# A change to a kernel

A Trainium2 kernel in raw Bass. Each change is traced through the code before it is run; then its result is given, and at the end why.

## The inputs

The reference program's inputs, by name, type and shape:

~~~text
x: float32 [12500, 32]
src: int32 [400000]
dst: int32 [400000]
edge_attr_16: float32 [400000, 16]
edge_attr_32: float32 [400000, 32]
L0_gnn_w1a: float32 [48, 96]
L0_gnn_b1a: float32 [96]
L0_gnn_w1b: float32 [96, 96]
L0_gnn_b1b: float32 [96]
L0_gnn_w2a: float32 [128, 48]
L0_gnn_b2a: float32 [48]
L0_gnn_w2b: float32 [48, 32]
L0_gnn_b2b: float32 [32]
L1_gnn_eps: float32 [1]
~~~

## The kernel

This version passes the check below. Parts that the changes do not touch are left out, as marked.

~~~python
from collections import namedtuple
from contextlib import ExitStack
import concourse.bass as bass
from concourse import mybir
P = 128
WINDOW = 48
WINDOW_SHARE_BITS = 16
WINDOW_SHARE = -(-(1 << WINDOW_SHARE_BITS) // WINDOW)
TILES = 5
CHUNK = TILES * P
SLOTS = 5
ROW_PAD = SLOTS
# ... lines 13 to 24 left out
Pick = namedtuple("Pick", "slot tile row place")
# ... lines 26 to 30 left out
BATCH_SLOTS = ((0, 1), (2, 3), (4,))
# ... lines 32 to 35 left out
def odd(turn):
    return turn.offset % 2
# ... lines 38 to 46 left out
def since(homes, n):
    count = len(homes)
    for back in range(1, count + 1):
        if homes[(n - back) % count] == homes[n]:
            return back
def gnn_kernel(nc, x, src_cols, src_picks, dst_cols, dst_rows, edge16, edge32, w1a, b1a, w1b_t, b1b,
               w2a, b2a, w2b, b2b, eps, out):
    N, D = x.shape
    EDGE_ROWS = edge16.shape[1]
    D_EDGE = EDGE_ROWS // TILES
    PICK_ROW = P - D
    CHUNKS = edge16.shape[0]
    H1 = b1a.shape[0]
    H2 = b2a.shape[0]
    NP = 125
    BLOCKS = N // NP
    ITERS = CHUNKS // SLOTS
    SUMS = H1 + 1
    H2C = H2 + 1
    R_PAD = 64
    PSUM_COLS = 512
    LN_BLOCKS = 20
    LN_STEPS = BLOCKS // LN_BLOCKS
    GROUP = P // D
    GROUPS = BLOCKS // GROUP
    STEP_GROUPS = LN_BLOCKS // GROUP
    ROW_SLOTS = 4
    BATCH = 4
    BATCHES = BLOCKS // BATCH
    PAIRS = BATCH // 2
    AHEAD = 3
    PIECES = BLOCKS // PIECE
    HIGH_BITS = 12
    SUMMANDS = 2 * D + 2
    OUT_PARTS = 5
    LATE_ENDS = (20, 40, 60, 80, 92, 100)
    PLACES = ITERS * PICK_ROWS
    SUM_COLS = max(N + 2 * WINDOW, P * BLOCKS)
    WIDES = 3
    SPLIT_ROWS = (slice(0, 112), slice(112, NP))
    assert ITERS == NP and 2 * D <= SUMS
    assert NP * BLOCKS == N and ITERS * SLOTS == CHUNKS and LN_BLOCKS * LN_STEPS == BLOCKS
# ... lines 89 to 94 stand in the diff
    projected_rows = nc.dram_tensor("projected_rows", [N, H1], F32, kind="Internal").ap()
    hidden_rows = nc.dram_tensor("hidden_rows", [N, D], F32, kind="Internal").ap()
    base_rows = nc.dram_tensor("base_rows", [ITERS, ROW_PAD], I32, kind="Internal").ap()
    base_line = nc.dram_tensor("base_line", [ITERS, SLOTS], F32, kind="Internal").ap()
    owner_rows = nc.dram_tensor("owner_rows", [ITERS, PICK_ROWS, P], F32, kind="Internal").ap()
    assert ROW_PAD == SLOTS
    far_rows = nc.dram_tensor("far_rows", [ITERS, ROW_PAD], I32, kind="Internal").ap()
    with ExitStack() as ctx:
        def sb(name, shape, dt=F32, scope=None):
            return (scope or ctx).enter_context(nc.sbuf_tensor(name, shape, dt))
        def sem(name):
            return ctx.enter_context(nc.semaphore(name))
        nodes = sb("nodes", [P, BLOCKS, D])
        hidden = sb("hidden", [P, BLOCKS, D])
        part_high = sb("part_high", [P, BLOCKS * D], F32R)
        part_low = sb("part_low", [P, BLOCKS * D], F32R)
        stats = sb("stats", [P, 4, BLOCKS])
        sums = sb("sums", [P, SUM_COLS])
        w_edge = sb("w_edge", [P, TILES, H1])
        w1b_ext_t = sb("w1b_ext_t", [P, SUMS])
        w2a_low = sb("w2a_low", [P, H2])
        w_mean = sb("w_mean", [P, P])
        w_out = sb("w_out", [P, GROUP, D])
        bias_self = sb("bias_self", [P, H2])
        eps_col = sb("eps_col", [P, 1])
        one_eps = sb("one_eps", [P, 1])
        ln_eps = sb("ln_eps", [P, 1])
        zero_col = sb("zero_col", [P, 1])
        ident = sb("ident", [P, P])
        window_i = sb("window_i", [P, WINDOW], I32)
        window_f = sb("window_f", [P, WINDOW])
        piece_i = sb("piece_i", [P, PIECES], I32)
        minus_piece = sb("minus_piece", [P, PIECES])
        sources = sb("sources", [P, CHUNKS, TILES], I32)
        destinations = sb("destinations", [P, CHUNKS, TILES], I32)
        offsets = destinations[:, :, :].bitcast(F32)
        places = sb("places", [P, ITERS, PICK_ROWS])
        low = sb("low", [P, SLOTS])
        high = sb("high", [P, SLOTS])
        low_i = sb("low_i", [P, ROW_PAD], I32)
        far_i = sb("far_i", [P, ROW_PAD], I32)
        far_n = sb("far_n", [P, ROW_PAD], I32)
# ... lines 137 to 158 left out
        bank = [ctx.enter_context(nc.psum_tensor(f"bank{k}", [P, PSUM_COLS], F32)) for k in range(8)]
# ... lines 160 to 183 left out
        SCRATCH_ROWS = SCRATCH_EDGES + SLOTS * CHUNK
        SCRATCH = SCRATCH_ROWS + 5 * PLACES
        assert SCRATCH <= SUM_COLS
        sources_by_iter = sources[:, :, :].rearrange("p (i k) t -> p i k t", k=SLOTS)
        by_iter = sums[:, SCRATCH_EDGES:SCRATCH_ROWS].bitcast(I32).rearrange("p (s e) -> p s e", e=CHUNK)
        def carve(n):
            first = SCRATCH_ROWS + n * PLACES
            return sums[:, first:first + PLACES]
# ... lines 192 to 194 left out
        FIRST_CODES = 4
        def move_rows(engine, to, of, done):
            for rows in SPLIT_ROWS:
                engine.dma_start(to(rows), of(rows)).then_inc(done, 16)
        ROWS_MOVED = 16 * len(SPLIT_ROWS)
        def rows_of_batch(picks, b):
            rows = [pick.row for pick in picks if pick.slot in BATCH_SLOTS[b]]
            return slice(min(rows), max(rows) + 1)
# ... lines 203 to 213 left out
        def centre(dve, step, s, blocks_of=ln_blocks):
            b = blocks_of(step)
            mean, total = stats[0:NP, 0, b], stats[0:NP, 1, b]
            nc.vector.tensor_reduce(total, nodes[0:NP, b, :], AX.X, ALU.add).then_inc(s["totals"], 1)
            dve.wait_ge(s["totals"], step + 1)
            nc.vector.tensor_scalar(mean, total, 1.0 / D, None, ALU.mult).then_inc(s["averaged"], 1)
# ... lines 220 to 222 left out
        def add_squares(dve, squares, step, s, blocks_of=ln_blocks):
            dve.wait_ge(s["squared"], step + 1)
            b = blocks_of(step)
            nc.vector.tensor_reduce(stats[0:NP, 1, b], squares[0:NP, 0:b.stop - b.start, :], AX.X,
                                    ALU.add).then_inc(s["spreads"], 1)
# ... lines 228 to 251 left out
        def segments(blocks):
            for j in range(PIECES):
                piece = piece_blocks(j)
                first, last = max(piece.start, blocks.start), min(piece.stop, blocks.stop)
                if first < last:
                    yield j, slice(first - piece.start, last - piece.start), slice(first - blocks.start, last - blocks.start)
# ... lines 258 to 269 left out
        def subtract_high(engine, blocks, high, p):
            for j, of_piece, of_step in segments(blocks):
                whole_blocks = slice(blocks.start + of_step.start, blocks.start + of_step.stop)
                last = engine.tensor_tensor(piece_of(part_low, j)[:, :, of_piece].rearrange("p f b -> p b f"),
# ... lines 274 to 283 left out
        def gathered_rows(k, row):
            flat = gathered[k][:, :, :].rearrange("p t n -> p (t n)")[:, 0:TILES * row]
            return flat.rearrange("p (t n) -> p t n", n=row)
# ... lines 287 to 290 left out
        def borrowed_steps(flat, s):
            return flat[:, s * LN_BLOCKS * D:(s + 1) * LN_BLOCKS * D].rearrange("p (b f) -> p b f", f=D)
        def prepare(scope):
# ... lines 294 to 337 left out
            def copy_projected(copy, on, g, done):
# ... lines 339 to 341 left out
                copy(projected[0:NP, g % ROW_SLOTS, :, :],
                     bank[2 + g % 2][0:NP, 0:GROUP * H1].rearrange("p (j n) -> p j n", n=H1)).then_inc(done, 1)
            with nc.Block() as block:
                @block.sync
                def _(sp):
                    def load_nodes(step):
                        move_rows(sp, lambda rows: nodes[rows, ln_blocks(step), :],
                                  lambda rows: x_view[rows, ln_blocks(step), :], x_in[step])
# ... lines 350 to 361 left out
                    for g in range(GROUPS):
                        done, count = moved(g)
                        sp.wait_ge(done, count)
                        move_rows(sp, lambda rows: projected_view[rows, g * GROUP:(g + 1) * GROUP, :],
                                  lambda rows: projected[rows, g % ROW_SLOTS, :, :], rows_out[g % ROW_SLOTS])
                        if g % STEP_GROUPS == 2:
                            k = g // STEP_GROUPS
                            move_rows(sp, lambda rows: by_iter[rows, k, :], lambda rows: dst_rows[rows, k, :], rows_in)
                        if g == TURN_CODES_AFTER + 1:
                            sp.wait_ge(codes_copied, 2)
                            move_rows(sp, lambda rows: owner_rows[rows, :, :], lambda rows: owner_in[rows, :, :],
# ... lines 373 to 376 left out
                def _(act):
                    def copy_turned(g):
# ... lines 379 to 381 left out
                        nc.scalar.copy(hidden_t[:, g % 2, 0:NP], bank[g % 2][:, 0:NP]).then_inc(turned_copied, 1)
                    def copy_self(g):
                        act.wait_ge(self_products, g + 1)
                        nc.scalar.copy(self_part[0:NP, g * GROUP:(g + 1) * GROUP, :],
                                       bank[4 + g % 2][0:NP, 0:GROUP * H2].rearrange("p (j n) -> p j n", n=H2)
# ... lines 387 to 399 left out
                    for step in range(LN_STEPS):
                        ahead = step + LEAD
                        for n, g in enumerate(groups_of(step)):
# ... lines 403 to 413 left out
                            if g == TURN_CODES_AFTER:
                                act.wait_ge(codes_turned, 2)
                                nc.scalar.copy(owner_in[0:ITERS, 0:FIRST_CODES, :].rearrange("p r e -> p (r e)"),
                                               bank[6][0:ITERS, 0:FIRST_CODES * P]).then_inc(codes_copied, 1)
                                nc.scalar.copy(owner_in[0:ITERS, FIRST_CODES:PICK_ROWS, :].rearrange("p r e -> p (r e)"),
                                               bank[7][0:ITERS, 0:(PICK_ROWS - FIRST_CODES) * P]
# ... lines 420 to 427 left out
                def _(pool):
# ... lines 429 to 437 left out
                    nc.gpsimd.iota(window_i[:, :], pattern=[[1, WINDOW]], base=0,
# ... lines 439 to 455 left out
                def _(pe):
                    pe.wait_ge(ident_ready, 1)
                    def turn(g):
# ... lines 459 to 461 left out
                        nc.tensor.transpose(bank[g % 2][:, 0:NP],
# ... lines 463 to 465 left out
                    for g in range(GROUPS):
# ... lines 467 to 474 left out
                        nc.tensor.matmul(bank[2 + g % 2][0:NP, 0:GROUP * H1], hidden_t[:, g % 2, 0:NP],
# ... lines 476 to 479 left out
                        nc.tensor.matmul(bank[4 + g % 2][0:NP, 0:GROUP * H2], hidden_t[:, g % 2, 0:NP],
                                         w_self[:, :, :].rearrange("p j n -> p (j n)"), start=True,
                                         stop=True).then_inc(self_products, 1)
                        if g == TURN_CODES_AFTER - 1:
                            pe.wait_ge(codes_ready, 1)
                            for pick in sorted(PICK_TABLE, key=lambda pick: pick.row):
                                first = pick.row < FIRST_CODES
                                to = bank[6] if first else bank[7]
                                column = (pick.row if first else pick.row - FIRST_CODES) * P
                                turn_codes = nc.tensor.transpose(to[0:ITERS, column:column + P],
                                                                 codes[:, :, pick.place], ident[:, :])
                                if pick.row in (FIRST_CODES - 1, PICK_ROWS - 1):
                                    turn_codes.then_inc(codes_turned, 1)
                @block.vector
                def _(dve):
# ... lines 495 to 501 left out
                    def divide():
                        dve.wait_ge(division, 2)
                        nc.vector.tensor_scalar(whole, picked_source, 1.0 / BLOCKS, 0.5 / BLOCKS - 0.5, ALU.mult,
                                                ALU.add).then_inc(division, 1)
                        dve.wait_ge(division, 3)
                        nc.vector.scalar_tensor_tensor(out=rest, in0=whole, scalar=float(-BLOCKS), in1=picked_source,
                                                       op0=ALU.mult, op1=ALU.add).then_inc(division, 1)
                    def correct():
# ... lines 510 to 512 left out
                        nc.vector.scalar_tensor_tensor(out=block_of, in0=carry, scalar=float(-BLOCKS), in1=rest,
                                                       op0=ALU.mult, op1=ALU.add).then_inc(division, 1)
                    def encode():
                        dve.wait_ge(division, 6)
                        nc.vector.tensor_tensor(rest, whole, carry, ALU.add).then_inc(division, 1)
# ... lines 518 to 526 left out
                        nc.vector.scalar_tensor_tensor(out=whole.bitcast(F32), in0=rest, scalar=float(PIECES),
                                                       in1=picked_source, op0=ALU.mult, op1=ALU.add
                                                       ).then_inc(codes_ready, 1)
                    def place():
                        nc.vector.scalar_tensor_tensor(out=places[:, :, :].rearrange("p i r -> p (i r)"),
                                                       in0=picked_source, scalar=float(-PIECE), in1=block_of,
                                                       op0=ALU.mult, op1=ALU.add).then_inc(places_ready, 1)
# ... lines 534 to 573 left out
        def sum_near_windows(layer, scope):
            width, row, table = (SUMS, H1, projected_rows) if layer == 0 else (2 * D, D, hidden_rows)
# ... lines 576 to 578 left out
            added = sem(f"added{layer}")
            indexed = sem(f"indexed{layer}")
            laid_out = sem(f"laid_out{layer}")
            rectified = sem(f"rectified{layer}")
# ... lines 583 to 587 left out
            ROUND = sum(PICKS)
# ... lines 589 to 607 left out
            if layer:
                turned = sem("turned2")
                joined = sem("joined")
                stored = sem("stored")
                rows_masked = sem("rows_masked")
                rows_split = sem("rows_split")
                joined_high = sem("joined_high")
                hidden_read = sem("hidden_read")
                message_parts = sb("message_parts", [P, SLOTS, TILES, SUMMANDS], F32R, scope=scope)
                onehot_r = sb("onehot_r", [P, SLOTS, TILES, WINDOW], F32R, scope=scope)
            owner_hot = sb(f"owner_hot{layer}", [P, PIECES * PICKS[1] * P], F32R, scope=scope)
            hot_cols, placed_cols = SLOTS * TILES * WINDOW, 2 * PITCH * D
            if layer == 0:
                hidden_flat = hidden[:, :, :].rearrange("p b f -> p (b f)")
                flat = hidden_flat[:, 0:hot_cols + placed_cols]
                base_all = hidden_flat[:, hot_cols + placed_cols:hot_cols + placed_cols + CHUNKS]
                onehots = flat[:, 0:hot_cols].rearrange("p (k t w) -> p k t w", k=SLOTS, w=WINDOW)
                onehot = [onehots[:, k, :, :] for k in range(SLOTS)]
                placed_flat = flat[:, hot_cols:hot_cols + placed_cols]
            else:
                onehot = [onehot_r[:, k, :, :] for k in range(SLOTS)]
                placed_flat = hidden[:, :, :].rearrange("p b f -> p (b f)")[:, 0:placed_cols]
            owner_homes = [owner_in] if layer == 0 else [owner_in, hidden[:, :, :].rearrange("p b f -> p (b f)")[
                :, placed_cols:placed_cols + PICK_ROWS * P].rearrange("p (r e) -> p r e", e=P)]
            def owners_of(turn):
                return owner_homes[odd(turn) if layer else 0]
            def wait_for_owners(act, turn):
                if layer == 0:
                    act.wait_ge(owners_in[0][0], 16 * number(turn) + 16)
                else:
                    act.wait_ge(owners_in[1][odd(turn)], 16 * (turn.half + turn.offset // 2) + 16)
            placed_halves = placed_flat.rearrange("p (s f b) -> p s f b", s=2, f=D)
            placed_rows = [placed_halves[:, half, :, :] for half in range(2)]
            def batch_hot(b, parity):
                first = PIECES * P * sum(pick.slot < BATCH_SLOTS[b][0] for pick in picks[1])
                rows = rows_of_batch(picks[parity], b)
                return owner_hot[0:NP, first:first + PIECES * P * (rows.stop - rows.start)]
            def pick_hot(pick, j, parity):
                b = BATCH_OF_SLOT[pick.slot]
                hots = batch_hot(b, parity).rearrange("p (j s e) -> p j s e", j=PIECES, e=P)
                return hots[:, j, pick.row - rows_of_batch(picks[parity], b).start, :]
            if layer == 0:
                LOOK, SELECT = 3, 3
                edge_home = [k % 3 for k in range(SLOTS)]
                pick_home = [5 + n % 2 for n in range(ROUND)]
                wide_home = [0, 1, 2, 0, 1] * 2
            else:
                LOOK, SELECT = 2, 1
                pick_home = [0, 1, 2, 5, 6, 7, 0, 1, 2, 5, 6, 7, 2, 5]
            window_banks = (3, 4)
            summands = width if layer == 0 else SUMMANDS
            def summand(k, t):
# ... lines 660 to 665 stand in the diff
            piece_order = [PIECES - 1, *range(PIECES - 1)]
            products_of_a_pick = [(j, part) for j in piece_order for part in (part_high, part_low)]
            def picks_of(k, turn):
                return [n for n, pick in enumerate(picks[odd(turn)]) if pick.slot == k]
            def tiles_in(k, parity):
                return TILES - sum(pick.slot == k for pick in picks[parity])
            def picks_before(turn):
                return before(turn, *PICKS)
            def chunks_before(turn):
                return before(turn, SLOTS, SLOTS)
            def place_in_round(n, turn):
                return n + (PICKS[0] if odd(turn) else 0)
            def out_blocks(part):
                return slice(part * BLOCKS // OUT_PARTS, (part + 1) * BLOCKS // OUT_PARTS)
            def picks_ahead(k, turn):
                if layer == 0:
                    return sum(pick.slot < k - 1 for pick in picks[odd(turn)]) - (k == 0)
                return sum(pick.slot < k for pick in picks[odd(turn)])
            def at(turn, k):
                return step_on(turn, k // SLOTS), k % SLOTS
            def count_ahead(engine, half):
                for rate in sorted({2 * SLOTS, sum(PICKS)}):
                    for count in range(4 * rate):
                        engine.lower_val(half * rate + count)
            FIRST, BEFORE_LAST, LAST = Turn(0, 0), Turn(0, ITERS - 2), Turn(0, ITERS - 1)
            HALVES = (ITERS - 1) // 2
            with nc.Block(no_gpsimd_drain=True) as block:
                @block.sync
                def _(sp):
                    def exchange_bounds():
                        sp.wait_ge(bounds_ready, 2)
                        sp.dma_start(base_line, low[0:ITERS, :]).then_inc(bounds_out, 16)
                        sp.dma_start(base_rows, low_i[0:ITERS, :]).then_inc(bounds_out, 16)
                        sp.dma_start(far_rows, far_n[0:ITERS, :]).then_inc(bounds_out, 16)
                        sp.wait_ge(bounds_out, 48)
                        sp.dma_start(base_all[:, :], base_line.rearrange("i s -> (i s)").partition_broadcast(P)
                                     ).then_inc(bounds_in, 16)
                        sp.dma_start(bases[:, :], base_rows.rearrange("i s -> (i s)").unsqueeze(0)
                                     ).then_inc(bounds_in, 16)
                        sp.dma_start(fars[:, :], far_rows.rearrange("i s -> (i s)").unsqueeze(0)
                                     ).then_inc(bounds_in, 16)
                    if layer == 0:
                        sp.dma_start(edges[0:EDGE_ROWS, slots_of(0), 0:P],
                                     edge16[0:SLOTS, :, :].rearrange("k d e -> d k e")).then_inc(edge_in, 16)
                    else:
                        sp.dma_start(edges[:, slots_of(0), :],
                                     edge32[0:SLOTS, :, :, :].rearrange("k p t d -> p k (t d)")).then_inc(edge_in, 16)
                    if layer == 0:
                        sp.wait_ge(owners_out, ROWS_MOVED)
                        load_owners(0, owner_in, owners_in[0][0])
                    else:
                        sp.wait_ge(hidden_read, 1)
                        load_owners(1, owners_of(Turn(0, 1)), owners_in[1][1])
                    if layer == 0:
                        sp.dma_start(destinations[:, :, :], dst_cols).then_inc(destinations_in, 16)
                        exchange_bounds()
                        sp.dma_start(eps_col[:, :], eps.partition_broadcast(P)).then_inc(late_weights_in, 16)
                        sp.dma_start(bias_self[:, :], b2a.partition_broadcast(P)).then_inc(late_weights_in, 16)
                        for j in range(2):
                            sp.dma_start(w_out[j * R_PAD:j * R_PAD + H2, j, :], w2b).then_inc(late_weights_in, 16)
                            sp.dma_start(w_out[j * R_PAD + H2:j * R_PAD + H2C, j, :],
                                         b2b.unsqueeze(0)).then_inc(late_weights_in, 16)
                    if layer == 0:
                        with sp.Fori(0, ITERS - 1) as i:
                            sp.wait_ge(squares_up, NBATCHES * i + NBATCHES)
                            load_owners(i + 1, owner_in, owners_in[0][0])
                    else:
                        def load_second_next(turn):
                            i = number(turn)
                            sp.wait_ge(squares_up, NBATCHES * i + NBATCHES)
                            load_owners(i + 2, owners_of(turn), owners_in[1][odd(turn)])
                        with sp.Fori(0, HALVES - 1) as half:
                            load_second_next(Turn(half, 0))
                            load_second_next(Turn(half, 1))
                        load_second_next(Turn(0, ITERS - 3))
                    if layer:
                        for part in range(OUT_PARTS):
                            sp.wait_ge(joined, (part + 1) * BATCHES // OUT_PARTS)
                            move_rows(sp, lambda rows: out_view[rows, out_blocks(part), :],
                                      lambda rows: nodes[rows, out_blocks(part), :], stored)
                        sp.wait_ge(stored, ROWS_MOVED * OUT_PARTS)
# ... lines 747 to 753 stand in the diff
                            pool.wait_ge(pieces_summed, picks_before(turn) + (ROUND + picks_ahead(k, turn)))
                        pool.sem_inc(opened, 1)
                        for t in range(tiles_in(k, odd(turn))):
                            if t == tiles_in(k, odd(turn)) // 2 and not first:
                                pool.wait_ge(halves_summed, picks_before(turn) + (picks_ahead(k, turn) + 1))
                                pool.sem_inc(opened, 1)
                            pool.indirect_dma_start(
                                gathered_rows(k, row)[:, t, :], None, table,
                                bass.IndirectOffsetOnAxis(ap=index(k, odd(turn))[:, t:t + 1], axis=0)
                            ).then_inc(gather_in[k], 16)
                    for k in range(SLOTS):
                        gathers(k, FIRST, first=True)
                    with pool.Fori(0, HALVES) as half:
                        count_ahead(pool, half)
                        for offset in (1, 2):
                            for k in range(SLOTS):
                                gathers(k, Turn(half, offset))
                @block.tensor
                def _(pe):
                    def sum_pieces(n, turn, early=False):
                        pick, home = picks[odd(turn)][n], place_in_round(n, turn)
                        if n == picks_of(BATCH_SLOTS[BATCH_OF_SLOT[pick.slot]][0], turn)[0]:
                            pe.wait_ge(owners_hot[BATCH_OF_SLOT[pick.slot]], number(turn) + 1)
                        if early or layer and since(pick_home, home) < 6:
                            pe.wait_ge(pieces_placed, picks_before(turn) + (n + ROUND + 1 - since(pick_home, home)))
                        for m, (j, part) in enumerate(products_of_a_pick):
                            rows = piece_of(part, j)
                            last = nc.tensor.matmul(
                                bank[pick_home[home]][:, 0:PITCH * D].rearrange(
                                    "p (f b) -> p f b", b=PITCH)[:, :, 0:rows.shape[2]],
                                pick_hot(pick, j, odd(turn)), rows,
                                start=(m == 0), stop=(m == len(products_of_a_pick) - 1))
                            if m == len(products_of_a_pick) // 2 - 1:
                                last.then_inc(halves_summed, 1)
                        last.then_inc(pieces_summed, 1)
                    def turn_pick(n, turn, early=False):
                        pe.wait_ge(picked, picks_before(turn) + (n + ROUND + 1))
                        if early:
                            pe.wait_ge(picks_copied, picks_before(turn) + (n + ROUND))
                        nc.tensor.transpose(bank[7][:, 0:P], wide_rows[wide_home[place_in_round(n, turn)]][:, :],
                                            ident[:, :]).then_inc(picks_turned, 1)
                    def edge_products(k, turn):
# ... lines 796 to 798 left out
                        nc.tensor.matmul(bank[edge_home[k]][:, 0:TILES * H1], edge_t(k, odd(turn)),
                                         w_edge[:, :, :].rearrange("p t n -> p (t n)"),
                                         start=True, stop=True).then_inc(multiplied, 1)
                    def scatter(k, turn):
                        pe.wait_ge(rectified, chunks_before(turn) + (k + SLOTS + 1))
                        pe.wait_ge(hot, chunks_before(turn) + (k + 1))
                        pe.wait_ge(summed, chunks_before(turn) + (k + SLOTS + 1 - len(window_banks)))
                        for t in range(TILES):
                            last = nc.tensor.matmul(bank[window_home(k, turn)][0:summands, 0:WINDOW],
# ... lines 808 to 810 left out
                    def chunks(turn, first=False, last=False):
                        for k in range(SLOTS):
# ... lines 813 to 823 left out
                            if not (first and k == 0):
# ... lines 825 to 829 left out
                    if layer == 0:
# ... lines 831 to 833 left out
                        nc.tensor.matmul(bank[window_banks[1]][0:SUMS, 0:H2], w1b_ext_t[0:H1, :], w2a_low[0:H1, :],
# ... lines 835 to 844 left out
                    chunks(FIRST, first=True)
# ... lines 846 to 852 left out
                    if layer:
                        pe.wait_ge(summed, SLOTS * ITERS + SLOTS)
                        for q in range(BATCHES):
                            if q >= len(bank):
                                pe.wait_ge(joined, q - len(bank) + 1)
                            for j in range(BATCH):
                                last = nc.tensor.transpose(bank[q % len(bank)][0:NP, j * P:(j + 1) * P],
# ... lines 860 to 862 left out
                def _(act):
                    def make_hots(b, turn):
# ... lines 865 to 870 left out
                        whole_batch = batch_hot(b, odd(turn))
                        hots = whole_batch.rearrange("p (j e) -> p j e", j=PIECES)
                        rows = owners_of(turn)[0:NP, rows_of_batch(picks[odd(turn)], b), :].rearrange("p r e -> p (r e)")
                        for j in range(PIECES):
                            last = nc.scalar.activation(hots[:, j, :], rows, ACT.Square,
# ... lines 876 to 880 left out
                    def copy_pick(n, turn):
                        slot = picks[odd(turn)][n].slot
                        act.wait_ge(picks_turned, picks_before(turn) + (n + ROUND + 1))
                        nc.scalar.copy(edge_t(slot, odd(turn))[PICK_ROW:P, :], bank[7][PICK_ROW:P, 0:P]
                                       ).then_inc(picks_copied, 1)
                    def rectify(k, turn):
                        if layer:
                            act.wait_ge(rows_split, chunks_before(turn) + (k + 1))
                            nc.scalar.activation(message_parts[:, k, :, 0:2 * D], message[k][:, :, 0:2 * D],
                                                 ACT.Relu).then_inc(rectified, 1)
                        else:
                            act.wait_ge(added, chunks_before(turn) + (k + SLOTS + 1))
                            tiles = tiles_in(k, odd(turn))
                            nc.scalar.activation(message[k][:, TILES - 1, 0:row],
                                                 bank[edge_home[k]][:, (TILES - 1) * H1:TILES * H1], ACT.Relu)
                            nc.scalar.activation(message[k][:, 0:tiles, 0:row], gathered_rows(k, row)[:, 0:tiles, :],
                                                 ACT.Relu).then_inc(rectified, 1)
                    def load_edges(turn):
                        i, slots = number(turn), slots_of(odd(turn))
# ... lines 900 to 920 left out
                    act.sem_inc(rectified, SLOTS)
# ... lines 922 to 943 left out
                def _(dve):
# ... lines 945 to 972 left out
                    def finish_preparation():
                        nc.vector.tensor_reduce(far_max[:, :], fars[:, :], AX.X, ALU.max).then_inc(farthest, 1)
                        dve.wait_ge(late_weights_in, 16 * N_LATE_WEIGHTS)
                        nc.vector.tensor_scalar(one_eps[:, :], eps_col[:, :], 1.0, None, ALU.add)
                        nc.vector.tensor_tensor(self_part[0:NP, :, :], self_part[0:NP, :, :],
                                                spread(bias_self[0:NP, :], BLOCKS, 1), ALU.add)
                        dve.wait_ge(farthest, 1)
                        nc.vector.tensor_copy(far_flag[:, :], far_max[:, :])
                    def select(n, turn, early=False):
                        pick, place = picks[odd(turn)][n], place_in_round(n, turn)
                        placed = placed_rows[placed_home[place]]
                        done = picks_before(turn)
                        dve.wait_ge(pieces_summed, done + (n + ROUND + 1))
                        if early:
                            dve.wait_ge(picked, done + (n + ROUND + 1 - since(placed_home, place)))
                        if n == 0:
                            dve.wait_ge(laid_out, 2 * number(turn) + 2)
                        nc.vector.scalar_tensor_tensor(
                            out=placed[:, :, :], in0=spread(window_f[:, 0:PITCH], D, 1),
                            scalar=places_now[:, odd(turn), pick.place:pick.place + 1],
                            in1=bank[pick_home[place]][:, 0:PITCH * D].rearrange("p (f b) -> p f b", f=D),
                            op0=ALU.is_equal, op1=ALU.mult).then_inc(pieces_placed, 1)
                        dve.wait_ge(pieces_placed, done + (n + ROUND + 1))
                        if layer == 0:
                            rows = wide_rows[wide_home[place]][:, PICK_ROW:P]
                        else:
                            rows = gathered_rows(pick.slot, row)[:, pick.tile, :]
                        nc.vector.tensor_reduce(rows, placed[:, :, :], AX.X, ALU.add).then_inc(picked, 1)
                    def mark(k, turn):
                        nc.vector.tensor_tensor(
                            onehot[k][:, :, :], spread(ramp[window_home(k, turn)], TILES, 1),
                            spread(offsets_now[:, odd(turn), k, :], WINDOW, 2), ALU.is_equal).then_inc(hot, 1)
                    def add_edges(k, turn):
                        counts = [16 * tiles_in(k, parity) for parity in range(2)]
                        dve.wait_ge(gather_in[k], before(turn, *counts) + counts[odd(turn)])
                        if layer == 0:
                            dve.wait_ge(multiplied, chunks_before(turn) + (k + SLOTS + 1))
                            tiles = tiles_in(k, odd(turn))
                            other = bank[edge_home[k]][:, 0:tiles * H1].rearrange("p (t n) -> p t n", n=H1)
                        else:
                            if k == 0:
                                dve.wait_ge(edge_in, 16 * number(turn) + 16)
                            dve.wait_ge(picked, picks_before(turn) + (picks_of(k, turn)[-1] + ROUND + 1))
# ... lines 1016 to 1024 stand in the diff
                                                ALU.arith_shift_right, ALU.logical_shift_left
                                                ).then_inc(rows_masked, 1)
                        dve.wait_ge(rows_masked, chunks_before(turn) + (k + 1))
                        nc.vector.tensor_tensor(low_rest, rows, high, ALU.subtract).then_inc(rows_split, 1)
                    def window_bases(chunk, count):
                        _, loaded = nc.values_load_multi_w_load_instructions(
                            bases[0:1, bass.ds(chunk, count)], engines=[mybir.EngineType.DVE], min_val=0, max_val=N - 1,
                            skip_runtime_bounds_check_because="find_bounds keeps every base within 0 and N - 1")
                        return loaded
                    def add_window(k, turn, base):
                        dve.wait_ge(windows, chunks_before(turn) + (k + SLOTS + 1))
                        dve.wait_ge(summed, chunks_before(turn) + (k + SLOTS))
                        nc.vector.tensor_tensor(sums[0:width, bass.ds(base, WINDOW)],
                                                sums[0:width, bass.ds(base, WINDOW)],
                                                bank[window_home(k, turn)][0:width, 0:WINDOW],
                                                ALU.add).then_inc(summed, 1)
                    def lay_out(turn):
                        i, parity = number(turn), odd(turn)
                        nc.vector.tensor_copy(offsets_now[:, parity, :, :], offsets[:, bass.ds(SLOTS * i, SLOTS), :]
                                              ).then_inc(laid_out, 1)
                        nc.vector.tensor_copy(places_now[:, parity, :],
                                              places[:, bass.ds(i, 1), :].rearrange("p o r -> p (o r)")
                                              ).then_inc(laid_out, 1)
                    def next_indices(turn):
                        nc.vector.tensor_copy(indices[:, odd(turn), :, :],
                                              sources[:, bass.ds(SLOTS * number(turn), SLOTS), :]).then_inc(indexed, 1)
                    def chunks(turn, first=False, last=False):
                        skipped = 2 if first else 0
                        bases_now = window_bases(SLOTS * number(turn) - 2 + skipped, SLOTS - skipped)
                        if not last:
                            next_indices(step_on(turn, 1))
                            lay_out(step_on(turn, 1))
                        for k in range(SLOTS):
                            earlier, slot = at(turn, k - 2)
                            closes = k >= skipped
                            base = bases_now[k - skipped] if closes else None
                            add_edges(k, turn)
                            if layer:
                                split_rows(k, turn)
                            if closes:
                                add_window(slot, earlier, base)
# ... lines 1066 to 1072 left out
                    dve.sem_inc(added, SLOTS)
# ... lines 1074 to 1079 left out
                    else:
                        nc.vector.scalar_tensor_tensor(out=nodes[0:NP, :, :], in0=hidden[0:NP, :, :],
                                                       scalar=one_eps[0:NP, 0:1], in1=nodes[0:NP, :, :],
                                                       op0=ALU.mult, op1=ALU.add).then_inc(hidden_read, 1)
                        nc.vector.memset(message_parts[:, :, :, 2 * D:SUMMANDS].bitcast(F32), 0.0)
                    if layer == 0:
                        dve.wait_ge(w_mean_made, 1)
                        nc.vector.tensor_copy(w_mean[0:SUMS, 0:H2], bank[window_banks[1]][0:SUMS, 0:H2]
# ... lines 1088 to 1095 left out
                    chunks(FIRST, first=True)
# ... lines 1097 to 1107 left out
                    def join(q, half, done):
                        b = slice(q * BATCH, (q + 1) * BATCH)
                        turned_rows = bank[q % len(bank)][0:NP, 0:BATCH * P].rearrange("p (b n) -> p b n", n=P)
                        nc.vector.tensor_tensor(nodes[0:NP, b, :], nodes[0:NP, b, :],
                                                turned_rows[:, :, half * D:(half + 1) * D], ALU.add).then_inc(done, 1)
# ... lines 1113 to 1120 left out
        def sum_far_windows(layer):
            width, row, table = (SUMS, H1, projected_rows) if layer == 0 else (D, D, hidden_rows)
# ... lines 1123 to 1126 left out
            far_onehot = messages[:, TILES:2 * TILES, 0:WINDOW]
            added, moved, hot, window = far_added, far_moved, far_hot, far_window
# ... lines 1129 to 1132 left out
            def chunk_messages(i, k):
                chunk = SLOTS * i + k
                with nc.Block() as block:
# ... lines 1136 to 1146 left out
                    def _(pool):
                        pool.wait_ge(staged, 16)
                        for t in range(TILES):
                            pool.indirect_dma_start(
                                gathered_rows(0, row)[:, t, :], None, table,
# ... lines 1152 to 1154 left out
                    def _(pe):
                        if layer == 0:
                            pe.wait_ge(edge_in, 16)
                            nc.tensor.matmul(bank[0][:, 0:TILES * H1], edge_t(0, 0)[0:EDGE_ROWS + 1, :],
# ... lines 1159 to 1161 left out
                    def _(act):
                        act.wait_ge(added, 1)
                        nc.scalar.activation(message[0][:, :, 0:row], gathered_rows(0, row), ACT.Relu)
                    @block.vector
                    def _(dve):
# ... lines 1167 to 1169 left out
                        if layer == 0:
                            dve.wait_ge(multiplied, 1)
                            other = bank[0][:, 0:TILES * H1].rearrange("p (t n) -> p t n", n=H1)
                        else:
                            dve.wait_ge(edge_in, 16)
                            other = edge_r(0, 0)
                        nc.vector.tensor_tensor(gathered_rows(0, row), gathered_rows(0, row), other,
                                                ALU.add).then_inc(added, 1)
                clear(staged, edge_in, multiplied, added)
            def add_window(base, w):
                with nc.Block() as block:
                    @block.vector
                    def _(dve):
                        nc.vector.tensor_scalar(far_offset[:, :], far_offset[:, :], float(-WINDOW), None,
                                                ALU.add).then_inc(moved, 1)
                        dve.wait_ge(moved, 1)
                        nc.vector.tensor_tensor(far_onehot, spread(window_f[:, :], TILES, 1),
                                                spread(far_offset[:, :], WINDOW, 2), ALU.is_equal).then_inc(hot, 1)
                        dve.wait_ge(window, 1)
                        first = nc.s_assert_within(base + w * WINDOW, 0, N - 1 + WINDOW)
                        nc.vector.tensor_tensor(sums[0:width, bass.ds(first, WINDOW)],
                                                sums[0:width, bass.ds(first, WINDOW)],
                                                bank[3][0:width, 0:WINDOW], ALU.add)
                    @block.tensor
                    def _(pe):
                        pe.wait_ge(hot, 1)
                        for t in range(TILES):
                            last = nc.tensor.matmul(bank[3][0:width, 0:WINDOW], message[0][:, t, 0:width],
# ... lines 1198 to 1201 left out
            with nc.If(some > 0):
                with nc.Fori(0, ITERS) as i:
                    for k in range(SLOTS):
                        chunk_messages(i, k)
                        base = nc.values_load(bases[0:1, bass.ds(ROW_PAD * i + k, 1)], min_val=0, max_val=N - 1)
                        last = nc.values_load(fars[0:1, bass.ds(ROW_PAD * i + k, 1)], min_val=0,
                                              max_val=(N - 1) // WINDOW)
# ... lines 1209 to 1217 left out
        def update_nodes(scope):
            inverse = sb("inverse", [P, 2, BATCH], scope=scope)
            update = sb("update", [P, AHEAD, BATCH, R_PAD], scope=scope)
# ... lines 1221 to 1251 left out
            with nc.Block(no_gpsimd_drain=True) as block:
                @block.tensor
                def _(pe):
                    def mean(q):
                        if q >= AHEAD:
                            pe.wait_ge(scaled, q - AHEAD + 1)
                        for j in range(BATCH):
                            last = nc.tensor.matmul(bank[q % AHEAD][0:NP, j * P:(j + 1) * P],
# ... lines 1260 to 1262 left out
                    def turn(q):
# ... lines 1264 to 1268 left out
                        for j in range(PAIRS):
                            last = nc.tensor.transpose(
                                bank[TURN + q % 2][:, j * NP:(j + 1) * NP],
# ... lines 1272 to 1277 left out
                    for q in range(BATCHES):
# ... lines 1279 to 1283 left out
                        for j in range(PAIRS):
                            last = nc.tensor.matmul(bank[OUTPUT + q % 2][0:NP, j * P:(j + 1) * P],
# ... lines 1286 to 1292 left out
                def _(act):
# ... lines 1294 to 1307 left out
                    for q in range(BATCHES):
# ... lines 1309 to 1313 left out
                        nc.scalar.copy(update_t[:, q % 2, :, 0:NP],
                                       bank[TURN + q % 2][:, 0:PAIRS * NP].rearrange("p (j n) -> p j n", n=NP)
# ... lines 1316 to 1328 left out
                def _(dve):
                    def first_layer(q):
                        s = q % AHEAD
                        dve.wait_ge(means, q + 1)
                        view = bank[s][0:NP, 0:BATCH * P].rearrange("p (b n) -> p b n", n=P)
# ... lines 1334 to 1343 left out
                        nc.vector.tensor_tensor(update[0:NP, s, :, 0:H2], update[0:NP, s, :, 0:H2],
                                                self_part[0:NP, blocks(q), :], ALU.add).then_inc(shifted, 1)
# ... lines 1346 to 1357 left out
                    for q in range(BATCHES):
# ... lines 1359 to 1362 left out
                        nc.vector.tensor_tensor(by_pair, by_pair,
                                                bank[OUTPUT + q % 2][0:NP, 0:PAIRS * P].rearrange(
                                                    "p (j c) -> p j c", c=P)[:, :, 0:2 * D], ALU.add).then_inc(advanced, 1)
# ... lines 1366 to 1382 left out
                def _(sp):
                    load_owners(0, owner_in, owners_in[1][0])
                    for step in range(LATE_STEPS):
                        sp.wait_ge(normed, step + 1)
                        move_rows(sp, lambda rows: hidden_view[rows, late_blocks(step), :],
                                  lambda rows: hidden[rows, late_blocks(step), :], hidden_out)
# ... lines 1389 to 1436 left out
~~~

## The check

Each version is built for the chip and then run in the instruction-level simulator with its race detector on. The run must end, and the outputs must be finite and agree with the reference within bounds. A version can fail by a data race, a semaphore race, a deadlock, NaN or inf, wrong values, a read of memory that it has not written, or a refusal by the build. The simulator fills memory that was never written with NaN and refuses most reads of bytes that still belong to an earlier tile.

## Change 1, to the kernel above

~~~diff
--- before.py
+++ after.py
@@ -89,6 +89,7 @@
     assert GROUP * GROUPS == BLOCKS and BATCH * BATCHES == BLOCKS and LN_BLOCKS % BATCH == 0
     assert (WINDOW - 1) * WINDOW_SHARE < 1 << WINDOW_SHARE_BITS and ITERS < P and H2C <= R_PAD and BATCH * H2C <= PSUM_COLS
     assert PIECES >= 3 and STEP_GROUPS == SLOTS and LN_STEPS >= 3 and PITCH <= WINDOW
+    assert 3 * WINDOW + TILES * D <= PSUM_COLS
     assert PITCH * D <= PSUM_COLS and EDGE_ROWS < PICK_ROW and PIECE <= PITCH == BLOCKS - (PIECES - 1) * PIECE
     assert all(block * PIECE_SHARE >> PIECE_SHARE_BITS == block // PIECE for block in range(BLOCKS))
     assert all(end % BATCH == 0 for end in LATE_ENDS) and LATE_ENDS[-1] == BLOCKS and PAIRS * NP <= PSUM_COLS and BATCHES % OUT_PARTS == 0 and BATCH * P <= PSUM_COLS
@@ -660,6 +661,9 @@
                 return message[k][:, t, 0:width] if layer == 0 else message_parts[:, k, t, :]
             def window_home(k, turn):
                 return window_banks[(odd(turn) + k) % 2]
+            def row_sums(k, turn):
+                flat = bank[window_home(k, turn)][:, 2 * WINDOW:2 * WINDOW + TILES * D]
+                return flat.rearrange("p (t d) -> p t d", d=D)
             placed_home = [n % 2 for n in range(ROUND)]
             ramp = {home: bank[home][:, PSUM_COLS - WINDOW:PSUM_COLS] for home in window_banks}
             GEN_STEP = (0, 1, 3) if layer == 0 else (0, 2, 4)
@@ -747,7 +751,10 @@
                 @block.gpsimd
                 def _(pool):
                     def gathers(k, turn, first=False):
-                        pool.wait_ge(rectified, chunks_before(turn) + (k + 1))
+                        if layer == 0:
+                            pool.wait_ge(rectified, chunks_before(turn) + (k + 1))
+                        elif not first:
+                            pool.wait_ge(added, chunks_before(turn) + (k + 1))
                         if not first:
                             if k == 0:
                                 pool.wait_ge(indexed, number(turn))
@@ -1016,9 +1023,10 @@
                             tiles = TILES
                             other = edge_r(k, odd(turn))
                         rows = gathered_rows(k, row)[:, 0:tiles, :]
-                        nc.vector.tensor_tensor(rows, rows, other, ALU.add).then_inc(added, 1)
+                        total = rows if layer == 0 else row_sums(k, turn)
+                        nc.vector.tensor_tensor(total, rows, other, ALU.add).then_inc(added, 1)
                     def split_rows(k, turn):
-                        rows = gathered_rows(k, row)
+                        rows = row_sums(k, turn)
                         high, low_rest = message[k][:, :, 0:D], message[k][:, :, D:2 * D]
                         dve.wait_ge(added, chunks_before(turn) + (k + SLOTS + 1))
                         nc.vector.tensor_scalar(high.bitcast(I32), rows.bitcast(I32), HIGH_BITS, HIGH_BITS,
~~~

### Trace

1. The diff, hunk by hunk.
   - An assert is added: `3 * WINDOW + TILES * D <= PSUM_COLS`.
   - `row_sums(k, turn)` is a new view of bank `window_home(k, turn)` (bank 3 or 4), columns `2 * WINDOW` to `2 * WINDOW + TILES * D`.
   - In layer 1 the Pool gathers wait on `added` instead of `rectified`, and the first round has no such wait.
   - In layer 1 `add_edges` writes its sum to `row_sums`, and `split_rows` reads it there. `gathered` is no longer overwritten in place.

2. Sizes. `STEP_GROUPS == SLOTS` gives 20 // GROUP = 5, so GROUP is 4 and D is 32. TILES * D is 160. The assert reads 144 + 160 = 304 <= 512 and holds. The bank layout becomes window at columns 0 to 47, row sums at 96 to 255, and `ramp` at 464 to 511. The bytes are disjoint and the view stays inside one 2 KiB bank. `row_sums` has shape [128, 5, 32], equal to `gathered_rows(k, D)` over five tiles.

3. Are the operands legal? The add reads `gathered` and `edge_r`, both outside PSUM, and writes fp32 to PSUM, a 4-byte dtype. The mask step has one PSUM input through a 4-byte bitcast. `tensor_tensor(low_rest, rows, high, ...)` has one PSUM input, with `high` in `message`. Layer 0 keeps `rows` as its output, and `split_rows` is called only under `if layer`. Nothing here calls for a build refusal.

4. Can Pool overwrite gathered rows too early? `dve.sem_inc(added, SLOTS)` starts the count at 5. For slot k of turn T the wait is `chunks_before + k + 1`. With T = 1 and k = 0 that is 6, and the first `add_edges(0, FIRST)` brings `added` to 6. For k = 4 it is 10, reached after `add_edges(4, FIRST)`. For a middle turn 60, k = 2, the threshold is 303, which is 5 + 295 + 3, the increment of slot 2 in turn 59. The last round is the same arithmetic. `add_edges` is now the last reader of that slot, since `split_rows` reads PSUM, so this release is sufficient. In the first round the old threshold was k + 1 against `act.sem_inc(rectified, SLOTS)`, which no gather data depended on. The hunk closes.

5. Does the sum reach the split? `dve.wait_ge(added, chunks_before(turn) + (k + SLOTS + 1))` stands in `split_rows` before the mask, so the same-engine read-after-write is covered. The second read follows in the same function. `row_sums(k)` is not rewritten until `add_edges(k + 2)`, which comes behind the `added` wait of `split_rows(k + 1)`.

6. Can `scatter(k)` disturb sums that are still needed? It waits for `rectified` of chunk k, which ACT raises only after `rows_split` of chunk k. Its start flag would clear has_written bits rather than the data of other columns. The values survive.

7. Who else uses the bank while `add_edges(k)` runs? `window_home` alternates by (odd + k) % 2. In turn 0 the homes are k=0:3, k=1:4, k=2:3, k=3:4, k=4:3. Turn 1 begins with k=0:4, so the alternation continues. Chunk k therefore shares its bank with chunk k - 2, into which TensorE writes rows 0 to 65, columns 0 to 47.

8. VectorE order for each k is printed as `add_edges(k, turn)`, then `split_rows(k, turn)`, then `add_window(slot, earlier, base)` with `earlier, slot = at(turn, k - 2)`. The wait that proves scatter k - 2 finished is `dve.wait_ge(windows, ...)` inside `add_window`. It comes after the two functions that now touch that bank. In the old code they touched no window bank, so that order was harmless.

9. Trip k = 2 of FIRST. `scatter(0)` needs `rectified` for chunk 0, `hot` for chunk 0, and `summed` at 0 + 5 + 1 - 2 = 4. None of these needs anything from VectorE iteration 2. It may still be writing bank 3 when `add_edges(2)` writes bank 3, and when `split_rows(2)` reads it. A middle trip is alike: for turn 60, k = 2, `scatter(0)` in bank 3 meets `add_edges(2)` in bank 3, and `add_window(0)` comes later. The last turn repeats it.

10. Could another wait in `add_edges(k)` imply that scatter k - 2 has ended? `gather_in[k]` comes from DMAs gated by `added`, `indexed`, `pieces_summed` and `halves_summed`. `edge_in` belongs to the edge loads. `picked` is VectorE's own count, resting on `pieces_summed` for slot k. `LOOK, SELECT = 2, 1` suggests that TensorE sums slot k's picks two slots ahead, before scatter k - 2. The lines of the TensorE loop that would confirm this are left out. In iteration k - 1, `add_window` proves only scatter k - 3. No printed wait covers scatter k - 2.

11. Do disjoint columns excuse it? The Trainium skill's PSUM page says TensorE and VectorE on the same bank and quadrant at once raise `PSUM_COLLISION` even at different addresses, and that guarding must go by bank. Scatter covers quadrants 0 to 2, and the sums cover all four. The overlap is real.

12. Remaining places. `mark(k)` already reads `ramp` in the same bank, and its call is among the left-out lines. No new wait depends on a later event: Pool is released earlier than before, and no deadlock cycle appears. The far path keeps its own `gathered_rows` addition.

13. Weighing. Capacity, operand rules, semaphore counts and data flow close. The one open fault is `add_edges` and `split_rows` of chunk k using bank 3 or 4 ahead of the `windows` wait for chunk k - 2. It first becomes possible at k = 2 of layer 1. The doubt lies in the unseen TensorE loop and in whether bank-level conflicts at disjoint columns are reported. The forecast is a PSUM bank conflict between the scatter matmul and the VectorE access.

Verdict before the run: it fails with a data race (chance of passing: 24 in 100).

### Result

The version failed with a data race.

~~~text
PsumBankConflict: PSUM bank conflict (core 0): PE WRITE(bank3) and the earlier DVE WRITE(bank3) both use PSUM bank 3, partitions 0-31, and nothing orders them: the earlier instruction is DVE instruction #3774 and engine PE is only synchronized with DVE instructions through #3763.
Prior Instruction I-8502 : DVE TensorTensor wait:S[picked1]>=18 out=[dt.float32@bank3_set+96:[[512, 128], [1, 160]]] in=[dt.float32@gathered2_set:[[480, 128], [1, 160]], dt.float32@edges_set+320:[[1600, 128], [1, 160]]] op=AluOpType.add  update:S[added1]++1
Current Instruction I-7127 :  PE Matmult wait:S[summed1]>=4 out=[dt.float32@bank3_set:[[512, 66], [1, 48]]] in=[dt.float32r@onehot_r_set:[[1200, 128], [1, 48]], dt.float32r@message_parts_set:[[1650, 128], [1, 66]]] start_tensor_calc=True stop_tensor_calc=False tile_size=(128, 128) tile_position=(0, 0) 
~~~

## Trying a fix

Steps 8 to 11 found this: `summed1` >= 4 marks the PE write as `scatter(0)`, and the earlier DVE write is the sum of `add_edges(2)`, both in `bank3`. The repair must make that sum wait for scatter k - 2 through `windows`.

~~~diff
--- before.py
+++ after.py
@@ -1024,4 +1024,6 @@
                             other = edge_r(k, odd(turn))
                         rows = gathered_rows(k, row)[:, 0:tiles, :]
+                        if layer:
+                            dve.wait_ge(windows, chunks_before(turn) + (k + SLOTS - 1))
                         total = rows if layer == 0 else row_sums(k, turn)
                         nc.vector.tensor_tensor(total, rows, other, ALU.add).then_inc(added, 1)
~~~

`add_window` awaits k + SLOTS + 1 for its own chunk, so k + SLOTS - 1 names chunk k - 2: 6 at k = 2, while 4 and 5 are met by the likely starting count of SLOTS. `split_rows` follows on the same queue, and `scatter(k)` rests on `rows_split` through `rectified`. Scatter k - 2 needs only earlier marks and sums. The main risk is a cycle through the left-out TensorE and ACT loops, which seems unlikely. Chance of passing: 84 in 100.

The patched version passed the check.

The pass confirms that the added `windows` wait orders the pair and closes no cycle; the patched version was not run on a chip. It cures the fault and keeps the sums in PSUM, but gives up the overlap of `add_edges(k)` and `split_rows(k)` with scatter k - 2. Calling `add_window` first would place its wait there too. The forecast guessed at left-out loops and the starting count. Its "only earlier marks and sums" omits `pe.wait_ge(rectified, ...)`.

## Why change 1 failed

The Trainium skill's PSUM page gives the deciding rule: accesses of two engines must be ordered per bank and quadrant, so disjoint columns do not help. Before the change these sums stayed in SBUF, in `gathered`.

A chip would be exposed too: the page measured `PSUM_COLLISION`, with colliding VectorE writes mostly dropped. Whether these two instructions would overlap in time on a chip is not run.

The trace in hindsight. The forecast of a failure was right. Steps 8 and 9 decided it, and both hold. Step 10 leaned on left-out TensorE lines and a guess from `LOOK, SELECT = 2, 1`, and step 9 took `mark`'s placement unseen. The failing run settles that no hidden wait orders the pair, and that the checker reports conflicts at disjoint columns of one bank. The patched version passes with that one wait added, so no second fault was hidden behind the first in this check.

To carry over. When a VectorE intermediate moves from SBUF into spare columns of a PSUM bank, list every access by TensorE or ScalarE to that bank in the quadrants that the intermediate covers, whatever its columns, and check that waits, directly or through a chain, order each one against the new writes and reads, in both directions.
